# Two graph-attention layers followed by a top-two mixture-of-experts feed-forward

A Trainium2 kernel in raw Bass, and a series of changes to it. Each change is traced through the code, then its result is given.

Five engine programs run in one block and are ordered by semaphores alone. The graph part normalises tiles of 125 rows, counts edges into `cnt` with one-hot matmuls, and runs two attention layers with 4 heads and 1 head. Routed rows are then scattered by expert into `xs_d`, and a pipelined loop over `total` tiles (a run-time count of at most 27) handles 128 rows per tile. Per tile PE transposes `xs` and runs `mm1` and `mm2`, ACT keeps the transposes, applies Gelu and scales the second bias into `fb2g`, and DVE adds the biases and applies the gate. Pool gathers the current rows of `out` into `base`, DVE adds them into `yb`, and Pool scatters `yb` back, with `tg_kept`, `base_loaded`, `y_drained`, `y_ready` and `y_stored` counting tiles.

## The inputs

The reference program's inputs, by name, type and shape:

~~~text
x: float32 [1250, 768]
src: int32 [40000]
dst: int32 [40000]
L0_gnn_W1: float32 [768, 1024]
L0_gnn_a_src1: float32 [4, 256]
L0_gnn_a_dst1: float32 [4, 256]
L0_gnn_b1: float32 [1024]
L0_gnn_g1: float32 [1024]
L0_gnn_be1: float32 [1024]
L0_gnn_Wr1: float32 [768, 1024]
L0_gnn_br1: float32 [1024]
L0_gnn_W2: float32 [1024, 768]
L0_gnn_a_src2: float32 [1, 768]
L0_gnn_a_dst2: float32 [1, 768]
L0_gnn_b2: float32 [768]
L0_gnn_g2: float32 [768]
L0_gnn_be2: float32 [768]
L0_gnn_Wr2: float32 [1024, 768]
L0_gnn_br2: float32 [768]
L0_ffn_W1: float32 [8, 768, 384]
L0_ffn_b1: float32 [8, 384]
L0_ffn_W2: float32 [8, 384, 768]
L0_ffn_b2: float32 [8, 768]
L0_ffn_Wr: float32 [768, 8]
L0_ffn_br: float32 [8]
~~~

## The kernel

This version passes the check below. Parts that the changes do not touch are left out, as marked.

~~~python
from contextlib import ExitStack
import numpy as np
import concourse.bass as bass
from concourse import mybir
F32 = mybir.dt.float32
BF16 = mybir.dt.bfloat16
I32 = mybir.dt.int32
U32 = mybir.dt.uint32
I16 = mybir.dt.int16
U16 = mybir.dt.uint16
ALU = mybir.AluOpType
ACT = mybir.ActivationFunctionType
AX = mybir.AxisListType.X
ds = bass.ds
N, D = 1250, 768
TP, NT = 125, 10
H, HC = 4, 256
C1 = H * HC
NE = 40000
EG, CG, EK = 80, 4, 125
NCH = EG * CG
GC = 15
WD, NW = 50, 25
WIN = (1, 2, 2, 3, 3, 3, 3, 3, 3, 2)
KD, K1 = D // 128, C1 // 128
X2 = 2 * D
E, FI = 8, 384
KF = FI // 128
CAP = 1280
XR = D + 1 + E
NONE = 1 << 20
NEG = -1.0e30
EPS = 1e-5
SLOPE = 0.2
MAGIC = 12582912.0
CHUNKS = [(0, 4), (4, 4), (8, 2)]
XW = HC + 1
D2 = D // 2
DW = D2 + 1
HN = N // 2
HT = NT // 2
PASSES = 2 * H
EBUF = 4
LM = (5 * 512, 2 * 512)
# ... lines 45 to 47 left out
PAIR = ((0, 1), (2, 4), (5, 6))
ROUTE = (9, 18, 26, 34, 43, 51, 60, 69, 78)
class Chain:
    def __init__(self, eng, sem):
        self.eng, self.sem, self.base, self.n = eng, sem, 0, 0
    def link(self, ins):
        self.n += 1
        ins.then_inc(self.sem, 1)
        self.eng.wait_ge(self.sem, self.base + self.n)
    def enter(self, trip, per):
        self.kept = self.base + self.n
        self.per = per
        self.base, self.n = self.kept + trip * per, 0
    def leave(self, passes):
        assert self.n == self.per, (self.n, self.per)
        self.base, self.n = self.kept + passes * self.per, 0
def gnn_ffn(nc, x, src, dst, W1, a_src1, a_dst1, b1, g1, be1, Wr1, br1, W2, a_src2, a_dst2, b2, g2, be2, Wr2,
            br2, F1, fb1, F2, fb2, Fr, fbr, out):
    res1_d = nc.dram_tensor("res1_d", (NT, TP, C1), F32, kind="Internal").ap()
    xr_d = nc.dram_tensor("xr_d", (NT, TP, D), F32, kind="Internal").ap()
    adm_d = nc.dram_tensor("adm_d", (2, H, NT, TP), F32, kind="Internal").ap()
    xs_d = nc.dram_tensor("xs_d", (E * CAP, XR), F32, kind="Internal").ap()
    out_t = out.rearrange("(t p) d -> t p d", p=TP)
    with ExitStack() as ctx:
        def region(name, words):
            return ctx.enter_context(nc.sbuf_tensor(name, [128, words], F32))
        def sem(name):
            return ctx.enter_context(nc.semaphore(name))
        RX = region("RX", NT * D)
        RW1 = region("RW1", KD * 2 * C1)
        RC = region("RC", NT * N // 2)
        RW2X = region("RW2X", K1 * X2 + NT * H * XW)
        RW2 = RW2X[:, 0:K1 * X2]
        RXL = RW2X[:, K1 * X2:K1 * X2 + NT * H * XW]
        RB = region("RB", 3 * C1 + 16)
        RK = region("RK", 1324)
        def carver(reg):
            at = [0]
            def take(words, rows=128):
                v = reg[0:rows, at[0]:at[0] + words]
                at[0] += words
                assert at[0] <= reg.shape[1], (at[0], reg.shape)
                return v
            return take
        def r3(v, a):
            return v.rearrange("p (a b) -> p a b", a=a)
# ... lines 94 to 117 left out
        iota8 = k(8, TP)
        base8 = k(8, TP)
        ix8 = k(8, TP).bitcast(U32)
        ixf = k(8, TP)
        oh = r3(k(2 * 8, TP), 2)
        ohs = k(8, TP)
        acum = k(8, TP)
        posn = k(8, TP)
        jnk8 = k(8, TP)
        posf = k(2, TP)
        fbr_bc = k(8, TP)
        nmx = k(2, TP)
        gsum = k(2, TP)
        gex = r3(k(2 * 8, TP), 2)
        lgk = r3(k(2 * 8, TP), 2)
        tok = k(NT, TP).bitcast(I32)
        wr_sb = r3(k(KD * E), KD)
        xall = r3(RX[0:TP, :], NT)
        xTt = [r3(RX[:, t * D:t * D + KD * TP], KD) for t in range(NT)]
        w1s = r3(RW1[:, 0:KD * C1], KD)
        wr1s = r3(RW1[:, KD * C1:2 * KD * C1], KD)
        xl = RXL[0:TP, :].rearrange("p (t h c) -> p t h c", t=NT, h=H)
        cnt = RC[0:TP, :].bitcast(U16).rearrange("p (m d) -> p m d", m=NT)
        abc = r3(RXL[:, 8 * H * XW:8 * H * XW + 2 * C1], 2)
        xn = [RB[0:TP, i * D:(i + 1) * D] for i in range(2)]
# ... lines 143 to 199 left out
        xr = [c(D, TP), RB[0:TP, 2 * D:3 * D]]
        xfr = [c(XR, TP), RB[0:TP, 3 * D:3 * D + XR]]
        as2_bc = c(N, TP)
        e2b = as2_bc
        hb2 = [c(D, TP)]
        bia2 = r3(RB[0:TP, 0:2 * D], 2)
        WE = KD * FI + KF * D
        WRING = 4
        wbuf = RW2X[:, 0:WRING * WE]
        d = carver(RXL[:, s0:NT * H * XW])
        pos_all = r3(d(NT * 2, TP).bitcast(U32), NT)
        mx8 = d(8, TP)
        pausep = d(5, 1)
        pausea = d(1, 1)
        cnt_f = d(8, 1)
        n_f = d(8, 1)
        incl = d(8, 1)
        one8 = d(8, 1)
        jump = d(8, 1)
        iota32 = d(32, 1)
        slot_f = r3(d(4 * 32, 1), 4)
        slot_i = r3(d(4 * 32, 1).bitcast(I32), 4)
        iscr2 = d(32, 1).bitcast(I32)
        past = r3(d(32 * (E - 1), 1), 32)
        hops = r3(d(32 * (E - 1), 1), 32)
        xfT = r3(d(KD * TP), KD)
        hb2.append(d(D, TP))
        f = carver(RW1)
        xs = f(XR)
        xsT = r3(f(KD * 128), KD)
        gb = f(FI)
        hT = r3(f(KF * 128), KF)
        ya = f(D)
        yb = f(D)
        base = f(D)
        fb2g = f(D)
        TR = 4
        tgr = f(TR * (1 + E))
        tgr_i = tgr.bitcast(I32)
        gate_now = f(1)
        tok_g = f(1).bitcast(I32)
        tok_s = f(1).bitcast(I32)
        fb1_bc = f(E * FI)
        fb2_bc = RC[:, 0:E * D]
        PSA = ctx.enter_context(nc.psum_tensor("PSA", [128, 8 * 512], F32))
        ps = [PSA[:, i * 512:(i + 1) * 512] for i in range(8)]
        ld_x0 = sem("ld_x0")
        ld_x = sem("ld_x")
        ld_e = sem("ld_e")
        ld_a = sem("ld_a")
        ld_w1 = [sem(f"ld_w1_{j}") for j in range(2)]
        ld_wr1 = sem("ld_wr1")
        ld_br1 = sem("ld_br1")
        ident_ready = sem("ident_ready")
        tabs_ready = sem("tabs_ready")
        consts = sem("consts")
        dve_own = sem("dve_own")
        pool_own = sem("pool_own")
        edges_ready = sem("edges_ready")
        edges_turned = sem("edges_turned")
# ... lines 260 to 348 left out
        ld_fb = sem("ld_fb")
        xs_loaded = sem("xs_loaded")
        xs_turned = sem("xs_turned")
        xs_kept = sem("xs_kept")
        mm1_done = sem("mm1_done")
        h_added = sem("h_added")
        h_ready = sem("h_ready")
        h_turned = sem("h_turned")
        h_kept = sem("h_kept")
        mm2_done = sem("mm2_done")
        y_ready = sem("y_ready")
        y_stored = sem("y_stored")
        gate_arg = sem("gate_arg")
        gate_exp = sem("gate_exp")
        tg_kept = sem("tg_kept")
        gate_set = sem("gate_set")
        tok_ready = sem("tok_ready")
        y_drained = sem("y_drained")
        base_loaded = sem("base_loaded")
        bias_ready = sem("bias_ready")
        block = ctx.enter_context(nc.Block())
        def step_wait(eng, i):
            p, m = divmod(i, NT)
            if m == NT - 1:
                eng.wait_ge(tile_done, HT * (p + 1))
            else:
                eng.wait_ge(row_step, (NT - 1) * p + m + 1)
        def rows(eng, o, i, s):
            eng.dma_start(o[0:112], i[0:112]).then_inc(s, 16)
            eng.dma_start(o[112:TP], i[112:TP]).then_inc(s, 16)
        @block.sync
        def _(sp):
# ... lines 381 to 387 left out
            rows(sp, xall[:, 1:NT, :], x_t[1:NT].rearrange("t p d -> p t d"), ld_x)
            sp.dma_start(abc[:, 0, :], a_src1.rearrange("h c -> (h c)")[None, :].to_broadcast([128, C1])).then_inc(ld_a, 16)
            sp.dma_start(abc[:, 1, :], a_dst1.rearrange("h c -> (h c)")[None, :].to_broadcast([128, C1])).then_inc(ld_a, 16)
            sp.dma_start(wr1s, Wr1.rearrange("(k p) c -> p k c", p=128)).then_inc(ld_wr1, 16)
            def zero_rows(rows_d, i):
                sp.dma_start(rows_d.rearrange("(p a) d -> p a d", p=128)[:, 8 * i:8 * i + 8, :],
                             zrow[:, None, :].to_broadcast([128, 8, XR])).then_inc(xs_zeroed, 16)
            sp.wait_ge(consts, 1)
            for t in range(NT):
# ... lines 397 to 405 left out
            for h in range(1, H):
                for half in range(2):
                    sp.dma_start(rrow[h].rearrange("p (e q d) -> p e q d", e=2, q=2)[:, half],
                                 adm_d[:, h].rearrange("q t d -> q (t d)")[None, :, half * HN:(half + 1) * HN]
                                 .to_broadcast([TP, 2, HN])).then_inc(rrow_loaded[h], 16)
            sp.dma_start(wr_sb, Fr.rearrange("(k p) e -> p k e", p=128)).then_inc(ld_wr, 16)
            sp.dma_start(fbr_bc, fbr[None, :].to_broadcast([TP, E])).then_inc(ld_wr, 16)
            sp.dma_start(off2, be2[None, :].to_broadcast([TP, D])).then_inc(ld_off, 16)
            sp.wait_ge(tile_done, HT * 2)
            sp.dma_start(w2s, W2.rearrange("(k p) c -> p k c", p=128)).then_inc(ld_w2, 16)
            sp.wait_ge(xs_zeroed, NT * 16)
            for m, w in enumerate((b1, g1, be1)):
                sp.dma_start(bia[:, m, :], w[None, :].to_broadcast([TP, C1])).then_inc(ld_bias, 16)
            sp.wait_ge(tile_done, HT * 6)
            sp.dma_start(br1_bc, br1[None, :].to_broadcast([TP, C1])).then_inc(ld_br1, 16)
            rows(sp, rsb, res1_d[0], res_loaded)
            sp.wait_ge(tile_done, HT * PASSES)
            sp.dma_start(xin, br2[None, :].to_broadcast([TP, D])).then_inc(ld_off, 16)
            for m, w in enumerate((a_src2, a_dst2)):
                sp.dma_start(a2bc[:, m].rearrange("p c w -> p (c w)"), w.to_broadcast([TP, D])).then_inc(ld_a2, 16)
            sp.dma_start(wr2s, Wr2.rearrange("(k p) c -> p k c", p=128)).then_inc(ld_wr2, 16)
            def store_xr(t):
                sp.wait_ge(xr_ready, t + 1)
                rows(sp, xr_d[t], stg[t % 2], xr_stored[t % 2])
            def load_x(t):
                rows(sp, xin, x_t[t], x_loaded)
# ... lines 432 to 445 left out
            for m, w in enumerate((b2, g2)):
                sp.dma_start(bia2[:, m, :], w[None, :].to_broadcast([TP, D])).then_inc(ld_d, 16)
            def load_expert(e):
                w0 = (e % WRING) * WE
                sp.dma_start(wbuf[:, w0:w0 + KD * FI].rearrange("p (k f) -> p k f", k=KD),
                             F1[e].rearrange("(k p) f -> p k f", p=128)).then_inc(w_in[e], 16)
                sp.dma_start(wbuf[:, w0 + KD * FI:w0 + WE].rearrange("p (k f) -> p k f", k=KF),
                             F2[e].rearrange("(k p) f -> p k f", p=128)).then_inc(w_in[e], 16)
            def load_xr(t):
                rows(sp, xr[t % 2], xr_d[t], xr_loaded[t % 2])
# ... lines 456 to 461 left out
            sp.wait_ge(prob2_ready, NT)
            sp.dma_start(fb2_bc.rearrange("p (e f) -> p e f", e=E), fb2[None].to_broadcast([128, E, D])).then_inc(ld_fb, 16)
            for t in range(NT):
                if t == NT - 1:
                    sp.wait_ge(row2_done, NT)
                    sp.dma_start(fb1_bc.rearrange("p (e f) -> p e f", e=E),
                                 fb1[None].to_broadcast([128, E, FI])).then_inc(ld_fb, 16)
                sp.wait_ge(x1_ready, t + 1)
                rows(sp, out_t[t], xr[t % 2], x1_stored[t % 2])
# ... lines 471 to 477 left out
            sp.wait_ge(rows_sent, 32 * NT)
            sp.dma_start(xs, xs_d[0:128, :]).then_inc(xs_loaded, 16)
            load_expert(2)
            load_expert(3)
# ... lines 482 to 492 left out
        def _(pool):
# ... lines 494 to 539 left out
            for i in range(2):
                pool.wait_ge(xr_stored[i], 32 * HT)
            own.link(g.iota(iscr2, pattern=[[1, 32]], base=0, channel_multiplier=0))
            own.link(g.tensor_copy(iota32, iscr2))
            own.link(g.memset(one8, 1.0))
            pool.wait_ge(xs_zeroed, NT * 16)
            def scatter(t):
                if t:
                    pool.wait_ge(rows_sent, 32 * t)
                pool.wait_ge(pos_ready, t + 1)
                for m in range(2):
                    g.indirect_dma_start(out=xs_d, out_offset=bass.IndirectOffsetOnAxis(ap=pos_all[:, t, m:m + 1], axis=0),
                                         in_=xfr[t % 2], in_offset=None).then_inc(rows_sent, 16)
            for t in range(NT):
                for m in range(2):
                    pool.wait_ge(var_ready, 2 * NT + 2 * t + m + 1)
                    g.tensor_tensor(rstd, veps, mhalf, ALU.pow).then_inc(rstd_ready, 1)
                if t:
                    scatter(t - 1)
            scatter(NT - 1)
            pool.wait_ge(slots_ready, 1)
            for i in range(2):
                pool.wait_ge(x1_stored[i], 32 * HT)
            def hold(i):
                g.tensor_tensor(pausep[:, i:i + 1], one8[:, 0:1], one8[:, 0:1], ALU.mult)
            def ring(n):
                return pool.snap((n % TR) * (1 + E), min_val=0, max_val=(TR - 1) * (1 + E))
            def get_rows():
                g.indirect_dma_start(out=base, out_offset=None, in_=out,
                                     in_offset=bass.IndirectOffsetOnAxis(ap=tok_g, axis=0), bounds_check=last_row,
                                     oob_is_err=False).then_inc(base_loaded, 16)
            def put_rows():
                g.indirect_dma_start(out=out, out_offset=bass.IndirectOffsetOnAxis(ap=tok_s, axis=0), in_=yb,
                                     in_offset=None, bounds_check=last_row, oob_is_err=False).then_inc(y_stored, 16)
            total = pool.value_load(slot_i[0:1, 2, 7:8], min_val=1, max_val=27)
            last_row = pool.to_reg(N - 1)
            pool.wait_ge(tg_kept, 1)
            g.tensor_copy(tok_g, tgr_i[:, 0:1])
            g.tensor_copy(tok_s, tgr_i[:, 0:1]).then_inc(tok_ready, 2)
            pool.wait_ge(tok_ready, 2)
            get_rows()
            with pool.Fori(1, total) as n:
                at = ring(n)
                before = pool.value_load(slot_i[0:1, 3, ds(n, 1)], min_val=16, max_val=16 * 27)
                pool.wait_ge(tok_ready, n * 2)
                pool.wait_ge(tg_kept, n + 1)
                pool.wait_ge(y_ready, n)
                hold(0)
                put_rows()
                g.tensor_copy(tok_g, tgr_i[:, ds(at, 1)]).then_inc(tok_ready, 1)
                pool.wait_ge(tok_ready, n * 2 + 1)
                pool.wait_ge(y_stored, before)
                hold(1)
                get_rows()
                pool.wait_ge(y_stored, n * 16)
                hold(2)
                g.tensor_copy(tok_s, tgr_i[:, ds(at, 1)]).then_inc(tok_ready, 1)
            pool.wait_ge(tok_ready, total * 2)
            pool.wait_ge(y_ready, total)
            hold(3)
            put_rows()
            pool.wait_ge(y_stored, total * 16)
            hold(4)
        @block.vector
        def _(dve):
            v = nc.vector
            own = Chain(dve, dve_own)
            def norm_stats(t):
                for m in range(2):
                    own.link(v.bn_stats(bst[:, m, :], xall[:, t, m * (D // 2):(m + 1) * (D // 2)]))
                v.memset(pause, 0.0)
                own.link(v.bn_aggr(mv, bst))
                v.tensor_scalar(veps, mv[:, 1:2], EPS, None, ALU.add).then_inc(var_ready, 1)
            def norm_apply(t):
                dve.wait_ge(rstd_ready, t + 1)
                if t >= 2:
                    dve.wait_ge(xt_turned, t - 1)
                v.tensor_scalar(xn[t % 2], xall[:, t, :], mv[:, 0:1], rstd, ALU.subtract, ALU.mult).then_inc(xn_ready, 1)
# ... lines 618 to 629 left out
            v.tensor_tensor(gbc, ones[0:EG, None, 0:NW].to_broadcast([EG, 2 * CG, NW]),
                            gmm[:, :, None].to_broadcast([EG, 2 * CG, NW]), ALU.mult).then_inc(edges_ready, 1)
            dve.wait_ge(edges_turned, 1)
            v.tensor_copy(qT[:, 0:NCH].rearrange("p (g c) -> p c g", c=CG), r3(ps[4][0:TP, 0:NCH], CG))
# ... lines 634 to 661 left out
            def window(w):
# ... lines 663 to 667 left out
                with dve.Fori(0, trips) as r:
                    dve.wait_ge(onehot_free[b], dve.snap(off + r + 1))
                    g0 = dve.snap(r * GC + lo).with_bounds(min_val=0, max_val=NCH - 1)
                    for c in range(GC):
# ... lines 672 to 676 left out
            def wa1_part(k0, k1):
                for i in range(k0 * 2 * H, k1 * 2 * H):
                    kk, m, h = i // (2 * H), i // H % 2, i % H
                    if i >= 3:
                        dve.wait_ge(wa1_step, i - 2)
                    v.tensor_tensor_reduce(
                        out=jnk[:, i % 3, :], in0=w1s[:, kk, h * HC:(h + 1) * HC], in1=abc[:, m, h * HC:(h + 1) * HC],
                        scale=1.0, scalar=0.0, op0=ALU.mult, op1=ALU.add,
                        accum_out=wa1[:, kk, m * H + h:m * H + h + 1]).then_inc(wa1_step, 1)
# ... lines 686 to 723 left out
            def join(i):
                dve.wait_ge(exp_ready, i + 1)
                e = ering[:, i % EBUF]
                v.tensor_tensor(e[:, 0], e[:, 0], e[:, 1], ALU.max).then_inc(exp_joined, 1)
            def weigh(i):
                p, m = divmod(i, NT)
                dve.wait_ge(exp_joined, i + 1)
                e = ering[:, i % EBUF, 0]
                v.scalar_tensor_tensor(e, e, 2.0, cnt[:, m, (p % 2) * HN:(p % 2 + 1) * HN], ALU.min,
                                       ALU.mult).then_inc(prob_ready, 1)
# ... lines 734 to 747 left out
            def ln_stats(t):
                for m in range(2):
                    own.link(v.bn_stats(bst[:, m, :], hn[t % 2][:, m * 512:(m + 1) * 512]))
                v.memset(pause, 0.0)
                own.link(v.bn_aggr(mv, bst))
                v.tensor_scalar(veps, mv[:, 1:2], EPS, None, ALU.add).then_inc(var_ready, 1)
            def ln_norm(t):
                dve.wait_ge(rstd_ready, NT + t + 1)
                own.link(v.tensor_scalar(hn[t % 2], hn[t % 2], mv[:, 0:1], rstd, ALU.subtract, ALU.mult))
                own.link(v.tensor_tensor(hn[t % 2], hn[t % 2], bia[:, 1, :], ALU.mult))
            def ln_out(t):
                own.link(v.tensor_tensor(hn[t % 2], hn[t % 2], bia[:, 2, :], ALU.add))
                if t == 0:
                    dve.wait_ge(ld_br1, 16)
                dve.wait_ge(res_loaded, 32 * (t + 1))
                own.link(v.scalar_tensor_tensor(hn[t % 2], hn[t % 2], 0.0, rsb, ALU.max, ALU.add))
                v.tensor_tensor(hn[t % 2], hn[t % 2], br1_bc, ALU.add).then_inc(h1_ready, 1)
# ... lines 765 to 772 left out
            def as2(t):
                dve.wait_ge(proj_kept, 2 * t + 2)
                for m, col in enumerate((as2c, ad2c)):
                    last = v.tensor_tensor_reduce(
                        out=jas2[:, t % 2, m],
                        in0=xl2[:, t, :, 0:D2], in1=a2bc[:, m], scale=1.0, scalar=0.0, op0=ALU.mult, op1=ALU.add,
                        accum_out=col[:, t:t + 1])
                last.then_inc(as2_ready, 1)
# ... lines 781 to 790 left out
            def ln_tile(t):
                ln_scale(t)
                ln_stats(t)
                ln_norm(t)
                ln_out(t)
# ... lines 796 to 825 left out
            for m in range(NT):
                dve.wait_ge(exp2_ready, m + 1)
                v.tensor_tensor(p2[m], p2[m], e2b, ALU.max).then_inc(exp2_joined, 1)
                dve.wait_ge(exp2_joined, m + 1)
                v.scalar_tensor_tensor(p2[m], p2[m], 2.0, cnt[:, m, :], ALU.min, ALU.mult).then_inc(prob2_ready, 1)
                if m == 2:
                    res_out(NT - 1)
            def d_stats(row):
                for m in range(2):
                    own.link(v.bn_stats(bst[:, m, :], row[:, m * D2:(m + 1) * D2]))
                v.memset(pause, 0.0)
                own.link(v.bn_aggr(mv, bst))
                v.tensor_scalar(veps, mv[:, 1:2], EPS, None, ALU.add).then_inc(var_ready, 1)
# ... lines 839 to 850 left out
            def d_x1(t):
                b = t % 2
                own.link(v.scalar_tensor_tensor(hb2[b], hb2[b], mv[:, 0:1], bia2[:, 1, :], ALU.subtract, ALU.mult))
                dve.wait_ge(rstd_ready, 2 * NT + 2 * t + 1)
                dve.wait_ge(xr_loaded[b], 32 * (t // 2 + 1))
                v.scalar_tensor_tensor(xr[b], hb2[b], rstd, xr[b], ALU.mult, ALU.add).then_inc(x1_ready, 1)
                dve.wait_ge(x1_ready, t + 1)
                d_stats(xr[b])
            def d_xf(t):
                b = t % 2
                dve.wait_ge(rstd_ready, 2 * NT + 2 * t + 2)
                if t >= 2:
                    dve.wait_ge(rows_sent, 32 * (t - 1))
                    dve.wait_ge(xf_turned, t - 1)
                v.tensor_scalar(xfr[b][:, 0:D], xr[b], mv[:, 0:1], rstd, ALU.subtract, ALU.mult).then_inc(xf_ready, 1)
# ... lines 866 to 905 left out
            own.link(v.tensor_copy(cnt_f, ps[7][0:1, 0:8]))
            own.link(v.tensor_scalar(n_f, cnt_f, 1.0 / 128, 127.0 / 128 - 0.498, ALU.mult, ALU.add))
            own.link(v.tensor_scalar(n_f, n_f, MAGIC, -MAGIC, ALU.add, ALU.add))
            own.link(v.tensor_scalar(n_f, n_f, 1.0, None, ALU.max))
            own.link(v.tensor_tensor_scan(incl, one8, n_f, 0.0, ALU.mult, ALU.add))
            own.link(v.tensor_scalar(jump, n_f, -128.0, float(CAP), ALU.mult, ALU.add))
            own.link(v.tensor_tensor(past, iota32[:, :, None].to_broadcast([1, 32, E - 1]),
                                     incl[:, None, 0:E - 1].to_broadcast([1, 32, E - 1]), ALU.is_ge))
            own.link(v.tensor_tensor(hops, past, jump[:, None, 0:E - 1].to_broadcast([1, 32, E - 1]), ALU.mult))
            v.tensor_reduce(slot_f[:, 0, :], past, AX, ALU.add)
            own.link(v.tensor_reduce(slot_f[:, 1, :], hops, AX, ALU.add))
            own.link(v.scalar_tensor_tensor(slot_f[:, 1, :], iota32, 128.0, slot_f[:, 1, :], ALU.mult, ALU.add))
            own.link(v.tensor_scalar(slot_f[:, 1, :], slot_f[:, 1, :], float(E * CAP - 128), None, ALU.min))
            own.link(v.tensor_tensor(hops, past, n_f[:, None, 0:E - 1].to_broadcast([1, 32, E - 1]), ALU.mult))
            own.link(v.tensor_reduce(slot_f[:, 3, :], hops, AX, ALU.add))
            own.link(v.tensor_scalar(slot_f[:, 3, :], slot_f[:, 3, :], 1.0, 16.0, ALU.max, ALU.mult))
            own.link(v.tensor_copy(slot_f[:, 2, 0:8], incl))
            own.link(v.tensor_scalar(slot_f[:, 2, 8:9], incl[:, 7:8], -1.0, None, ALU.add))
            v.tensor_copy(slot_i, slot_f).then_inc(slots_ready, 1)
            dve.wait_ge(slots_ready, 1)
            def expert(n):
                return dve.value_load(slot_i[0:1, 0, ds(n, 1)], min_val=0, max_val=E - 1)
            def add_b1(n):
                if isinstance(n, int) and n == 0:
                    e = 0
                else:
                    e = expert(n)
                dve.wait_ge(mm1_done, n + 1)
                if not (isinstance(n, int) and n == 0):
                    dve.wait_ge(h_turned, n)
                v.tensor_tensor(gb, ps[2][:, 0:FI], fb1_bc[:, ds(e * FI, FI)], ALU.add).then_inc(h_added, 1)
            def add_b2(n):
                dve.wait_ge(mm2_done, n + 1)
                dve.wait_ge(bias_ready, n + 1)
                dve.wait_ge(y_ready, n)
                for m in range(2):
                    last = v.scalar_tensor_tensor(ya[:, m * 384:(m + 1) * 384], ps[4 + m][:, 0:384], gate_now,
                                                  fb2g[:, m * 384:(m + 1) * 384], ALU.mult, ALU.add)
                last.then_inc(y_drained, 1)
                dve.wait_ge(y_drained, n + 1)
                dve.wait_ge(base_loaded, n * 16 + 16)
                dve.wait_ge(y_stored, n * 16)
                v.tensor_tensor(yb, ya, base, ALU.add).then_inc(y_ready, 1)
            dve.wait_ge(ld_fb, 32)
            total = dve.value_load(slot_i[0:1, 2, 7:8], min_val=1, max_val=27)
            add_b1(0)
            with dve.Fori(1, total) as n:
                add_b1(n)
                add_b2(n - 1)
            add_b2(dve.value_load(slot_i[0:1, 2, 8:9], min_val=0, max_val=26))
        @block.scalar
        def _(act):
            s = nc.scalar
            def xt_keep(t):
                act.wait_ge(xt_turned, t + 1)
                s.copy(xTt[t][:, 0:4, :].rearrange("p a b -> p (a b)"), ps[6][:, 0:4 * TP]).then_inc(xt_ready, 1)
                s.copy(xTt[t][:, 4:6, :].rearrange("p a b -> p (a b)"), ps[7][:, 0:2 * TP]).then_inc(xt_ready, 1)
            def dense_keep(t, j):
                act.wait_ge(dense_done, 2 * t + j + 1)
                s.copy(xl[:, t, 2 * j:2 * j + 2, 0:HC], r3(ps[j][0:TP, :], 2)).then_inc(dense_act, 1)
            def hist_keep(w):
                act.wait_ge(hist_done, w + 1)
                s.copy(cnt[:, :, w * WD:(w + 1) * WD], r3(ps[2 + w % 2][0:TP, 0:NT * WD], NT)).then_inc(hist_kept, 1)
            def small_keep(t):
                act.wait_ge(small_done, t + 1)
                s.copy(as_ad[:, t, :], ps[5][0:TP, 400:408]).then_inc(small_kept, 1)
            xt_keep(0)
            w = 0
# ... lines 974 to 986 left out
            def mask(t):
                if t == 0:
                    act.wait_ge(hist_kept, NW)
                else:
                    act.wait_ge(lm_done, t)
                s.activation(lmt, cnt[:, :, t * TP:(t + 1) * TP], ACT.Relu, bias=ones[0:TP, 0:1],
                             scale=-1.0).then_inc(lmt_ready, 1)
            def res_keep(n):
                t, j = divmod(n, 2)
                act.wait_ge(res1_done, n + 1)
                if t and j == 0:
                    act.wait_ge(res1_stored, 32 * t)
                s.copy(rst[:, j * 512:(j + 1) * 512], ps[j][0:TP, :]).then_inc(res1_kept, 1)
            act.wait_ge(dense_act, 2 * NT)
            mask(0)
            res_keep(0)
            res_keep(1)
            for h in range(H):
                for c, (b0, nb) in enumerate(CHUNKS):
                    i = 3 * h + c
                    act.wait_ge(asb_done, i + 1)
                    s.copy(as_bc[:, h, b0 * TP:(b0 + nb) * TP], ps[2 + i % 3][0:TP, 0:nb * TP]).then_inc(asb_kept, 1)
                if h == 0:
                    mask(1)
# ... lines 1011 to 1016 left out
            def rrow_keep(c):
                act.wait_ge(rrow_done, c + 1)
                s.copy(rrow[0][:, c * 500:(c + 1) * 500], ps[5 + c % 3][0:TP, 0:500]).then_inc(rrow_kept, 1)
            def exps(p, m):
                h, i = p // 2, p * NT + m
# ... lines 1022 to 1032 left out
            def hb_keep(p, i):
                n = HT * p + i
                act.wait_ge(tile_done, n + 1)
                s.copy(hb[:, (p % 2) * HT + i, p // 2, :], ps[n % 7][0:TP, 0:XW]).then_inc(hb_kept, 1)
            def h1_keep(t):
                for m in range(2):
                    act.wait_ge(h1_turned, 2 * t + m + 1)
                    s.copy(h1T[t % 3][:, 4 * m:4 * m + 4, :], r3(ps[5 + m][:, 0:4 * TP], 4)).then_inc(h1_kept, 1)
            def proj_keep(t):
                for m in range(2):
                    act.wait_ge(proj_done, 2 * t + m + 1)
                    s.copy(xl2[:, t, m, 0:D2], ps[m][0:TP, 0:D2]).then_inc(proj_kept, 1)
            for c in range(5):
                rrow_keep(c)
            res_keep(NT + 3)
            act.wait_ge(adm_turned, 1)
            s.copy(admT, ps[7][0:2 * H * NT, 0:TP]).then_inc(admT_ready, 1)
            for i in range(EBUF):
                exps(0, i)
# ... lines 1052 to 1070 left out
            def mask2(t):
                if t >= 2:
                    act.wait_ge(lm2_done, t - 1)
                s.activation(lmt2[:, t % 2], cnt[:, :, t * TP:(t + 1) * TP], ACT.Relu, bias=ones[0:TP, 0:1],
                             scale=-1.0).then_inc(lmt2_ready, 1)
# ... lines 1076 to 1078 left out
            for c, (b0, nb) in enumerate(CHUNKS):
                act.wait_ge(asb2_done, c + 1)
                s.copy(as2_bc[:, b0 * TP:(b0 + nb) * TP], ps[c][0:TP, 0:nb * TP]).then_inc(asb2_kept, 1)
            for t in range(2, NT):
                mask2(t)
            for c in range(5):
                act.wait_ge(rrow2_done, c + 1)
                s.copy(r2row[:, c * 500:(c + 1) * 500], ps[RR2[c]][0:TP, 0:500]).then_inc(rrow2_kept, 1)
            act.wait_ge(rrow2_kept, 5)
            for m in range(NT):
# ... lines 1089 to 1094 left out
            for t in range(NT):
                act.wait_ge(xf_turned, t + 1)
                s.copy(xfT[:, 0:4, :], r3(ps[3][:, 0:4 * TP], 4)).then_inc(xf_kept, 1)
                s.copy(xfT[:, 4:6, :], r3(ps[7][:, 0:2 * TP], 2)).then_inc(xf_kept, 1)
                act.wait_ge(gate_arg, t + 1)
                s.activation(gex[:, t % 2, :], lgk[:, t % 2, :], ACT.Exp, bias=nmx[:, t % 2:t % 2 + 1],
                             accum_out=gsum[:, t % 2:t % 2 + 1]).then_inc(gate_exp, 1)
            def tg_at(n):
                if isinstance(n, int):
                    return (n % TR) * (1 + E)
                return act.snap((n % TR) * (1 + E), min_val=0, max_val=(TR - 1) * (1 + E))
            def xs_keep(n):
                act.wait_ge(xs_turned, n + 1)
                if not (isinstance(n, int) and n == 0):
                    act.wait_ge(mm1_done, n)
                s.copy(xsT[:, 0:4, :], r3(ps[0][:, 0:512], 4)).then_inc(xs_kept, 1)
                s.copy(xsT[:, 4:6, :], r3(ps[1][:, 0:256], 2)).then_inc(xs_kept, 1)
                at = tg_at(n)
                s.copy(tgr[:, ds(at, 1 + E)].bitcast(I32), xs[:, D:XR].bitcast(I32)).then_inc(tg_kept, 1)
            def load_xs(n):
                row = act.value_load(slot_i[0:1, 1, ds(n, 1)], min_val=0, max_val=E * CAP - 128)
                act.wait_ge(xs_turned, n)
                act.wait_ge(tg_kept, n)
                act.dma_start(xs, xs_d[ds(row, 128), :]).then_inc(xs_loaded, 16)
            def bias2(n):
                e = act.value_load(slot_i[0:1, 0, ds(n, 1)], min_val=0, max_val=E - 1)
                at = act.snap(tg_at(n) + e + 1, min_val=1, max_val=TR * (1 + E) - 1)
                if not (isinstance(n, int) and n == 0):
                    act.wait_ge(y_drained, n)
                act.wait_ge(tg_kept, n + 1)
                s.copy(gate_now, tgr[:, ds(at, 1)]).then_inc(gate_set, 1)
                act.wait_ge(gate_set, n + 1)
                s.activation(fb2g, fb2_bc[:, ds(e * D, D)], ACT.Copy, scale=gate_now).then_inc(bias_ready, 1)
            def gelu(n):
                act.wait_ge(h_added, n + 1)
                s.activation(gb, gb, ACT.Gelu).then_inc(h_ready, 1)
            def h_keep(n):
                act.wait_ge(h_turned, n + 1)
                if not (isinstance(n, int) and n == 0):
                    act.wait_ge(mm2_done, n)
                s.copy(hT, r3(ps[3][:, 0:FI], KF)).then_inc(h_kept, 1)
            xs_keep(0)
            act.wait_ge(slots_ready, 1)
            total = act.value_load(slot_i[0:1, 2, 7:8], min_val=1, max_val=27)
            load_xs(1)
            gelu(0)
            xs_keep(1)
            load_xs(2)
            h_keep(0)
            with act.Fori(1, total) as n:
                gelu(n)
                bias2(n - 1)
                xs_keep(n + 1)
                load_xs(n + 2)
                h_keep(n)
            bias2(act.value_load(slot_i[0:1, 2, 8:9], min_val=0, max_val=26))
            act.wait_ge(xs_loaded, act.snap(total * 16 + 32))
            s.copy(pausea, one8[:, 0:1])
        @block.tensor
        def _(pe):
            mm = nc.tensor.matmul
            tr = nc.tensor.transpose
            idt = ident[0:TP, 0:TP]
            def turn_x(t):
                pe.wait_ge(xn_ready, t + 1)
                if t:
                    pe.wait_ge(xt_ready, 2 * t)
                for kk in range(KD):
                    last = tr(ps[6 + kk // 4][:, (kk % 4) * TP:(kk % 4 + 1) * TP], xn[t % 2][:, kk * 128:(kk + 1) * 128], idt)
                last.then_inc(xt_turned, 1)
            def dense(t, j):
                if t == 0:
                    pe.wait_ge(ld_w1[j], 16)
                else:
                    pe.wait_ge(dense_act, 2 * t - 1 + j)
                for kk in range(KD):
                    last = mm(ps[j][0:TP, :], xTt[t][:, kk, :], w1s[:, kk, j * 512:(j + 1) * 512], start=(kk == 0),
                              stop=(kk == KD - 1))
                last.then_inc(dense_done, 1)
            def small(t):
                if t == 0:
                    pe.wait_ge(wa1_ready, 1)
                else:
                    pe.wait_ge(small_kept, t)
                for kk in range(KD):
                    last = mm(ps[5][0:TP, 400:408], xTt[t][:, kk, :], wa1[:, kk, :], start=(kk == 0), stop=(kk == KD - 1))
                last.then_inc(small_done, 1)
            def hist(w):
# ... lines 1183 to 1190 left out
                with pe.Fori(0, trips) as r:
                    pe.wait_ge(onehot_ready[b], pe.snap(off + r + 1))
                    for c in range(GC):
                        last = mm(hp, ohq[:, b, c * TP:(c + 1) * TP], ohk[:, b, c, :], start=False, stop=False,
# ... lines 1195 to 1235 left out
            def spread(out, col):
                return mm(out, col.to_broadcast([TP, TP]), idt, start=True, stop=True)
            def mask_turn(t, lm0, src):
                for m in range(NT):
                    c0 = lm0 + m * TP
                    cut = min(TP, -c0 % 512)
                    for n0, n1 in ((0, cut), (cut, TP)):
                        if n1 > n0:
                            last = mm(PSA[0:TP, c0 + n0:c0 + n1], src[:, m, :], negib[:, n0:n1], start=True, stop=True)
                return last
# ... lines 1246 to 1281 left out
            def rrow_turn(h, c):
                bank = 5 + c % 3
                if c >= 3:
                    pe.wait_ge(rrow_kept, c - 2)
                for n in range(4):
                    half, q, i = (4 * c + n) // 10, (4 * c + n) // 5 % 2, (4 * c + n) % 5
                    last = spread(ps[bank][0:TP, n * TP:(n + 1) * TP], adm[:, q, h, half * HT + i:half * HT + i + 1])
                last.then_inc(rrow_done, 1)
# ... lines 1290 to 1403 left out
            def d_logits(t):
                pe.wait_ge(xf_kept, 2 * t + 2)
                for kk in range(KD):
                    last = mm(ps[7][0:TP, 256:264], xfT[:, kk, :], wr_sb[:, kk, :], start=(kk == 0), stop=(kk == KD - 1))
                last.then_inc(router_done, 1)
            def d_rank(t):
                pe.wait_ge(top_ready, t + 1)
                mm(ps[7][0:TP, 272:280], upper[0:TP, :], ohs, start=True, stop=False)
                mm(ps[7][0:TP, 272:280], ones[0:TP, 0:TP], acum, start=False, stop=True).then_inc(rank_done, 1)
            pe.wait_ge(ones2_ready, 1)
            pe.wait_ge(rrow2_kept, 5)
# ... lines 1415 to 1435 left out
            def expert(n):
                return pe.value_load(slot_i[0:1, 0, ds(n, 1)], min_val=0, max_val=E - 1)
            def xs_turn(n):
                pe.wait_ge(xs_loaded, 16 * (n + 1))
                if not (isinstance(n, int) and n == 0):
                    pe.wait_ge(xs_kept, 2 * n)
                for kk in range(KD):
                    last = tr(ps[kk // 4][:, (kk % 4) * 128:(kk % 4 + 1) * 128], xs[:, kk * 128:(kk + 1) * 128], ident)
                last.then_inc(xs_turned, 1)
            def mm1(n):
                e = 0 if isinstance(n, int) and n == 0 else expert(n)
                w0 = 0 if isinstance(n, int) and n == 0 else pe.snap((e % WRING) * WE, min_val=0, max_val=(WRING - 1) * WE)
                pe.wait_ge(w_ready, e + 1)
                pe.wait_ge(xs_kept, 2 * n + 2)
                if not (isinstance(n, int) and n == 0):
                    pe.wait_ge(h_added, n)
                for kk in range(KD):
                    last = mm(ps[2][:, 0:FI], xsT[:, kk, :], wbuf[:, ds(w0 + kk * FI, FI)], start=(kk == 0),
                              stop=(kk == KD - 1))
                last.then_inc(mm1_done, 1)
            def mm2(n):
                e = expert(n)
                w0 = pe.snap((e % WRING) * WE + KD * FI, min_val=0, max_val=WRING * WE)
                pe.wait_ge(h_kept, n + 1)
                if not (isinstance(n, int) and n == 0):
                    pe.wait_ge(y_drained, n)
                for kk in range(KF):
                    for c in range(2):
                        last = mm(ps[4 + c][:, 0:384], hT[:, kk, :], wbuf[:, ds(w0 + kk * D + c * 384, 384)],
                                  start=(kk == 0), stop=(kk == KF - 1))
                last.then_inc(mm2_done, 1)
            def h_turn(n):
                pe.wait_ge(h_ready, n + 1)
                if not (isinstance(n, int) and n == 0):
                    pe.wait_ge(h_kept, n)
                for kk in range(KF):
                    last = tr(ps[3][:, kk * 128:(kk + 1) * 128], gb[:, kk * 128:(kk + 1) * 128], ident)
                last.then_inc(h_turned, 1)
            xs_turn(0)
            mm1(0)
            pe.wait_ge(slots_ready, 1)
            total = pe.value_load(slot_i[0:1, 2, 7:8], min_val=1, max_val=27)
            xs_turn(1)
            h_turn(0)
            with pe.Fori(1, total) as n:
                mm1(n)
                xs_turn(n + 1)
# ... lines 1483 to 1485 left out
_INS = ["x", "src", "dst", "L0_gnn_W1", "L0_gnn_a_src1", "L0_gnn_a_dst1", "L0_gnn_b1", "L0_gnn_g1", "L0_gnn_be1",
# ... lines 1487 to 1489 left out
def kernel(**inputs):
# ... lines 1491 to 1494 left out
    for name in _INS:
        a = np.ascontiguousarray(inputs[name])
        arrays[f"in_{name}"] = a
        args.append(nc.dram_tensor(f"in_{name}", a.shape, mybir.dt.from_np(a.dtype), kind="ExternalInput").ap())
    args.append(nc.dram_tensor("out_0", (N, D), F32, kind="ExternalOutput").ap())
# ... lines 1500 to 1503 left out
~~~

## The check

Each version is built for the chip and then run in the instruction-level simulator with its race detector on. The run must end, and the outputs must be finite and agree with the reference within bounds. A version can fail by a data race (a PSUM bank conflict among them), a semaphore race, a deadlock, NaN or inf, wrong values, a read of memory that it has not written, or a refusal by the build. The simulator fills memory that was never written with NaN and refuses most reads of bytes that still belong to an earlier tile.

## Change 1, to the kernel above

~~~diff
--- before.py
+++ after.py
@@ -209,7 +209,7 @@
         d = carver(RXL[:, s0:NT * H * XW])
         pos_all = r3(d(NT * 2, TP).bitcast(U32), NT)
         mx8 = d(8, TP)
-        pausep = d(5, 1)
+        pausep = d(1, 1)
         pausea = d(1, 1)
         cnt_f = d(8, 1)
         n_f = d(8, 1)
@@ -560,46 +560,36 @@
             pool.wait_ge(slots_ready, 1)
             for i in range(2):
                 pool.wait_ge(x1_stored[i], 32 * HT)
-            def hold(i):
-                g.tensor_tensor(pausep[:, i:i + 1], one8[:, 0:1], one8[:, 0:1], ALU.mult)
-            def ring(n):
-                return pool.snap((n % TR) * (1 + E), min_val=0, max_val=(TR - 1) * (1 + E))
-            def get_rows():
+            def get_rows(n):
+                at = 0
+                if not (isinstance(n, int) and n == 0):
+                    at = pool.snap((n % TR) * (1 + E), min_val=0, max_val=(TR - 1) * (1 + E))
+                    before = pool.value_load(slot_i[0:1, 3, ds(n, 1)], min_val=16, max_val=16 * 27)
+                pool.wait_ge(tg_kept, n + 1)
+                g.tensor_copy(tok_g, tgr_i[:, ds(at, 1)]).then_inc(tok_ready, 1)
+                pool.wait_ge(tok_ready, 2 * n + 1)
+                if not (isinstance(n, int) and n == 0):
+                    pool.wait_ge(y_stored, before)
                 g.indirect_dma_start(out=base, out_offset=None, in_=out,
                                      in_offset=bass.IndirectOffsetOnAxis(ap=tok_g, axis=0), bounds_check=last_row,
                                      oob_is_err=False).then_inc(base_loaded, 16)
-            def put_rows():
+                if not (isinstance(n, int) and n == 0):
+                    pool.wait_ge(y_stored, n * 16)
+                g.tensor_copy(tok_s, tgr_i[:, ds(at, 1)]).then_inc(tok_ready, 1)
+                pool.wait_ge(tok_ready, 2 * n + 2)
+            def put_rows(n):
+                pool.wait_ge(y_ready, n + 1)
                 g.indirect_dma_start(out=out, out_offset=bass.IndirectOffsetOnAxis(ap=tok_s, axis=0), in_=yb,
                                      in_offset=None, bounds_check=last_row, oob_is_err=False).then_inc(y_stored, 16)
             total = pool.value_load(slot_i[0:1, 2, 7:8], min_val=1, max_val=27)
             last_row = pool.to_reg(N - 1)
-            pool.wait_ge(tg_kept, 1)
-            g.tensor_copy(tok_g, tgr_i[:, 0:1])
-            g.tensor_copy(tok_s, tgr_i[:, 0:1]).then_inc(tok_ready, 2)
-            pool.wait_ge(tok_ready, 2)
-            get_rows()
+            get_rows(0)
             with pool.Fori(1, total) as n:
-                at = ring(n)
-                before = pool.value_load(slot_i[0:1, 3, ds(n, 1)], min_val=16, max_val=16 * 27)
-                pool.wait_ge(tok_ready, n * 2)
-                pool.wait_ge(tg_kept, n + 1)
-                pool.wait_ge(y_ready, n)
-                hold(0)
-                put_rows()
-                g.tensor_copy(tok_g, tgr_i[:, ds(at, 1)]).then_inc(tok_ready, 1)
-                pool.wait_ge(tok_ready, n * 2 + 1)
-                pool.wait_ge(y_stored, before)
-                hold(1)
-                get_rows()
-                pool.wait_ge(y_stored, n * 16)
-                hold(2)
-                g.tensor_copy(tok_s, tgr_i[:, ds(at, 1)]).then_inc(tok_ready, 1)
-            pool.wait_ge(tok_ready, total * 2)
-            pool.wait_ge(y_ready, total)
-            hold(3)
-            put_rows()
+                put_rows(n - 1)
+                get_rows(n)
+            put_rows(pool.value_load(slot_i[0:1, 2, 8:9], min_val=0, max_val=26))
             pool.wait_ge(y_stored, total * 16)
-            hold(4)
+            own.link(g.tensor_tensor(pausep, one8[:, 0:1], one8[:, 0:1], ALU.mult))
         @block.vector
         def _(dve):
             v = nc.vector
~~~

The Pool tail is regrouped into `get_rows(n)` and `put_rows(n)`, the `hold` instructions go, and one linked write to `pausep` ends it. Two things are to be checked: whether `tok_g` and `tok_s` are rewritten only after the indirect DMA that reads them has finished, and whether each indirect DMA is ordered behind its waits on `y_ready` and `y_stored` without a `hold` between.

In trip n Pool runs `put_rows(n - 1)` and then `get_rows(n)`. The former waits for `y_ready` at n, which DVE posts behind `dve.wait_ge(base_loaded, n * 16 + 16)`, for tile n - 1 a wait for 16n. All n gathers have landed before `tok_g` is rewritten. The copy into `tok_s` stands behind `pool.wait_ge(y_stored, n * 16)`, the full count of the n scatters that read it.

The Trainium skill's page "DMA: Bandwidth & Descriptors" states that semaphore waits happen on the issuing sequencer before dispatch, so a wait holds the DMA behind it without an engine instruction between. The scatter of tile n - 1 follows `tok_ready` at 2n and `y_ready` at n. The gather of tile n follows `tok_ready` at 2n + 1 and `y_stored` at `before`.

`before` is 16 times the tiles of earlier experts, with a floor of 16, so it never exceeds the 16n that n issued scatters post. Since `get_rows(n)` also waits for 16n, one scatter is in flight at a time and partial counts cannot mix. `total * 16` closes the last scatter.

Verdict: it passes the check.

Result: the version passed the check.

## Change 2, on top of change 1

~~~diff
--- before.py
+++ after.py
@@ -210,7 +210,6 @@
         pos_all = r3(d(NT * 2, TP).bitcast(U32), NT)
         mx8 = d(8, TP)
         pausep = d(1, 1)
-        pausea = d(1, 1)
         cnt_f = d(8, 1)
         n_f = d(8, 1)
         incl = d(8, 1)
@@ -237,8 +236,7 @@
         tgr = f(TR * (1 + E))
         tgr_i = tgr.bitcast(I32)
         gate_now = f(1)
-        tok_g = f(1).bitcast(I32)
-        tok_s = f(1).bitcast(I32)
+        tok_now = f(1).bitcast(I32)
         fb1_bc = f(E * FI)
         fb2_bc = RC[:, 0:E * D]
         PSA = ctx.enter_context(nc.psum_tensor("PSA", [128, 8 * 512], F32))
@@ -362,9 +360,7 @@
         gate_exp = sem("gate_exp")
         tg_kept = sem("tg_kept")
         gate_set = sem("gate_set")
-        tok_ready = sem("tok_ready")
-        y_drained = sem("y_drained")
-        base_loaded = sem("base_loaded")
+        tok_kept = sem("tok_kept")
         bias_ready = sem("bias_ready")
         block = ctx.enter_context(nc.Block())
         def step_wait(eng, i):
@@ -560,34 +556,24 @@
             pool.wait_ge(slots_ready, 1)
             for i in range(2):
                 pool.wait_ge(x1_stored[i], 32 * HT)
-            def get_rows(n):
-                at = 0
-                if not (isinstance(n, int) and n == 0):
-                    at = pool.snap((n % TR) * (1 + E), min_val=0, max_val=(TR - 1) * (1 + E))
-                    before = pool.value_load(slot_i[0:1, 3, ds(n, 1)], min_val=16, max_val=16 * 27)
+            def keep_tok(n):
+                at = pool.snap((n % TR) * (1 + E), min_val=0, max_val=(TR - 1) * (1 + E))
                 pool.wait_ge(tg_kept, n + 1)
-                g.tensor_copy(tok_g, tgr_i[:, ds(at, 1)]).then_inc(tok_ready, 1)
-                pool.wait_ge(tok_ready, 2 * n + 1)
-                if not (isinstance(n, int) and n == 0):
-                    pool.wait_ge(y_stored, before)
-                g.indirect_dma_start(out=base, out_offset=None, in_=out,
-                                     in_offset=bass.IndirectOffsetOnAxis(ap=tok_g, axis=0), bounds_check=last_row,
-                                     oob_is_err=False).then_inc(base_loaded, 16)
                 if not (isinstance(n, int) and n == 0):
                     pool.wait_ge(y_stored, n * 16)
-                g.tensor_copy(tok_s, tgr_i[:, ds(at, 1)]).then_inc(tok_ready, 1)
-                pool.wait_ge(tok_ready, 2 * n + 2)
-            def put_rows(n):
+                g.tensor_copy(tok_now, tgr_i[:, ds(at, 1)]).then_inc(tok_kept, 1)
+                pool.wait_ge(tok_kept, n + 1)
+            def add_rows(n):
                 pool.wait_ge(y_ready, n + 1)
-                g.indirect_dma_start(out=out, out_offset=bass.IndirectOffsetOnAxis(ap=tok_s, axis=0), in_=yb,
-                                     in_offset=None, bounds_check=last_row, oob_is_err=False).then_inc(y_stored, 16)
+                g.indirect_dma_start(out=out, out_offset=bass.IndirectOffsetOnAxis(ap=tok_now, axis=0), in_=yb,
+                                     in_offset=None, bounds_check=N - 1, oob_is_err=False,
+                                     compute_op=ALU.add).then_inc(y_stored, 16)
             total = pool.value_load(slot_i[0:1, 2, 7:8], min_val=1, max_val=27)
-            last_row = pool.to_reg(N - 1)
-            get_rows(0)
+            keep_tok(0)
+            add_rows(0)
             with pool.Fori(1, total) as n:
-                put_rows(n - 1)
-                get_rows(n)
-            put_rows(pool.value_load(slot_i[0:1, 2, 8:9], min_val=0, max_val=26))
+                keep_tok(n)
+                add_rows(n)
             pool.wait_ge(y_stored, total * 16)
             own.link(g.tensor_tensor(pausep, one8[:, 0:1], one8[:, 0:1], ALU.mult))
         @block.vector
@@ -906,9 +892,6 @@
             own.link(v.tensor_reduce(slot_f[:, 1, :], hops, AX, ALU.add))
             own.link(v.scalar_tensor_tensor(slot_f[:, 1, :], iota32, 128.0, slot_f[:, 1, :], ALU.mult, ALU.add))
             own.link(v.tensor_scalar(slot_f[:, 1, :], slot_f[:, 1, :], float(E * CAP - 128), None, ALU.min))
-            own.link(v.tensor_tensor(hops, past, n_f[:, None, 0:E - 1].to_broadcast([1, 32, E - 1]), ALU.mult))
-            own.link(v.tensor_reduce(slot_f[:, 3, :], hops, AX, ALU.add))
-            own.link(v.tensor_scalar(slot_f[:, 3, :], slot_f[:, 3, :], 1.0, 16.0, ALU.max, ALU.mult))
             own.link(v.tensor_copy(slot_f[:, 2, 0:8], incl))
             own.link(v.tensor_scalar(slot_f[:, 2, 8:9], incl[:, 7:8], -1.0, None, ALU.add))
             v.tensor_copy(slot_i, slot_f).then_inc(slots_ready, 1)
@@ -927,15 +910,11 @@
             def add_b2(n):
                 dve.wait_ge(mm2_done, n + 1)
                 dve.wait_ge(bias_ready, n + 1)
-                dve.wait_ge(y_ready, n)
+                dve.wait_ge(y_stored, n * 16)
                 for m in range(2):
-                    last = v.scalar_tensor_tensor(ya[:, m * 384:(m + 1) * 384], ps[4 + m][:, 0:384], gate_now,
+                    last = v.scalar_tensor_tensor(yb[:, m * 384:(m + 1) * 384], ps[4 + m][:, 0:384], gate_now,
                                                   fb2g[:, m * 384:(m + 1) * 384], ALU.mult, ALU.add)
-                last.then_inc(y_drained, 1)
-                dve.wait_ge(y_drained, n + 1)
-                dve.wait_ge(base_loaded, n * 16 + 16)
-                dve.wait_ge(y_stored, n * 16)
-                v.tensor_tensor(yb, ya, base, ALU.add).then_inc(y_ready, 1)
+                last.then_inc(y_ready, 1)
             dve.wait_ge(ld_fb, 32)
             total = dve.value_load(slot_i[0:1, 2, 7:8], min_val=1, max_val=27)
             add_b1(0)
@@ -1110,7 +1089,7 @@
                 e = act.value_load(slot_i[0:1, 0, ds(n, 1)], min_val=0, max_val=E - 1)
                 at = act.snap(tg_at(n) + e + 1, min_val=1, max_val=TR * (1 + E) - 1)
                 if not (isinstance(n, int) and n == 0):
-                    act.wait_ge(y_drained, n)
+                    act.wait_ge(y_ready, n)
                 act.wait_ge(tg_kept, n + 1)
                 s.copy(gate_now, tgr[:, ds(at, 1)]).then_inc(gate_set, 1)
                 act.wait_ge(gate_set, n + 1)
@@ -1139,7 +1118,7 @@
                 h_keep(n)
             bias2(act.value_load(slot_i[0:1, 2, 8:9], min_val=0, max_val=26))
             act.wait_ge(xs_loaded, act.snap(total * 16 + 32))
-            s.copy(pausea, one8[:, 0:1])
+            s.copy(gate_now[0:1], one8[0:1, 0:1])
         @block.tensor
         def _(pe):
             mm = nc.tensor.matmul
@@ -1448,7 +1427,7 @@
                 w0 = pe.snap((e % WRING) * WE + KD * FI, min_val=0, max_val=WRING * WE)
                 pe.wait_ge(h_kept, n + 1)
                 if not (isinstance(n, int) and n == 0):
-                    pe.wait_ge(y_drained, n)
+                    pe.wait_ge(y_ready, n)
                 for kk in range(KF):
                     for c in range(2):
                         last = mm(ps[4 + c][:, 0:384], hT[:, kk, :], wbuf[:, ds(w0 + kk * D + c * 384, 384)],
~~~

The gather into `base` and the add in `add_b2` give way to an accumulating indirect DMA from `yb` into `out`, and ACT's closing copy now writes `gate_now[0:1]`. Two things are to be checked: whether each accumulating DMA has landed before the next touches `out`, and whether every read of `gate_now` has finished before that closing copy writes it.

In each trip Pool runs `keep_tok(n)` and then `add_rows(n)`. `keep_tok(n)` contains `pool.wait_ge(y_stored, n * 16)`, and each accumulating DMA adds 16, so DMAs 0 to n - 1 have posted their full count before DMA n is issued. `pool.wait_ge(x1_stored[i], 32 * HT)` covers the earlier stores to `out`. This place holds.

For the last tile, ACT reads `gate_now` as the scale of `s.activation(fb2g, fb2_bc[:, ds(e * D, D)], ACT.Copy, scale=gate_now)`, which posts `bias_ready`. Between it and `s.copy(gate_now[0:1], one8[0:1, 0:1])` stands only `act.wait_ge(xs_loaded, act.snap(total * 16 + 32))`. That counts transfers: one from SP, two before the ACT loop, total - 1 in it, all issued ahead of the closing `bias2`. It says nothing about the activation, so the copy overwrites partition 0 of `gate_now` with no order against that read.

DVE's read in the last `add_b2` is a second fault: on a chip row 0 can get the gate 1.0. That read starts only after `bias_ready`, so the activation's read is met first.

Verdict: it fails with a data race.

Result: the version failed with a data race.

~~~text
RaceCondition: Single-core race (core 0)
WRITE(RW1) without proper synchronization with prior op READ(RW1) which is Activation instruction #635, but this WRITE is only synchronized with Activation instructions through #634.
Prior Instruction I-7191 : ACT Activation out=[dt.float32@RW1_set+4617:[[12288, 128], [1, 768]]] in=[dt.float32@RC_set:R[Activation_tmp_7189][[6250, 128], [1, 768]], 0, dt.float32@RW1_set+5421:[[12288, 128], [1, 1]], 0] func=ActivationFunctionType.Copy  update:S[bias_ready]++1
Current Instruction I-7197 : ACT TensorCopy wait:S[xs_loaded]>=R[Activation_tmp_7194] out=[dt.float32@RW1_set+5421:[[12288, 1], [1, 1]]] in=[dt.float32@RW2X_set+20041:[[22568, 1], [1, 1]]] 
~~~

## Change 3, on top of change 1

~~~diff
--- before.py
+++ after.py
@@ -210,7 +210,6 @@
         pos_all = r3(d(NT * 2, TP).bitcast(U32), NT)
         mx8 = d(8, TP)
         pausep = d(1, 1)
-        pausea = d(1, 1)
         cnt_f = d(8, 1)
         n_f = d(8, 1)
         incl = d(8, 1)
@@ -237,8 +236,7 @@
         tgr = f(TR * (1 + E))
         tgr_i = tgr.bitcast(I32)
         gate_now = f(1)
-        tok_g = f(1).bitcast(I32)
-        tok_s = f(1).bitcast(I32)
+        tok_now = f(1).bitcast(I32)
         fb1_bc = f(E * FI)
         fb2_bc = RC[:, 0:E * D]
         PSA = ctx.enter_context(nc.psum_tensor("PSA", [128, 8 * 512], F32))
@@ -362,9 +360,6 @@
         gate_exp = sem("gate_exp")
         tg_kept = sem("tg_kept")
         gate_set = sem("gate_set")
-        tok_ready = sem("tok_ready")
-        y_drained = sem("y_drained")
-        base_loaded = sem("base_loaded")
         bias_ready = sem("bias_ready")
         block = ctx.enter_context(nc.Block())
         def step_wait(eng, i):
@@ -560,36 +555,23 @@
             pool.wait_ge(slots_ready, 1)
             for i in range(2):
                 pool.wait_ge(x1_stored[i], 32 * HT)
-            def get_rows(n):
-                at = 0
-                if not (isinstance(n, int) and n == 0):
-                    at = pool.snap((n % TR) * (1 + E), min_val=0, max_val=(TR - 1) * (1 + E))
-                    before = pool.value_load(slot_i[0:1, 3, ds(n, 1)], min_val=16, max_val=16 * 27)
+            def keep_tok(n):
+                at = pool.snap((n % TR) * (1 + E), min_val=0, max_val=(TR - 1) * (1 + E))
                 pool.wait_ge(tg_kept, n + 1)
-                g.tensor_copy(tok_g, tgr_i[:, ds(at, 1)]).then_inc(tok_ready, 1)
-                pool.wait_ge(tok_ready, 2 * n + 1)
-                if not (isinstance(n, int) and n == 0):
-                    pool.wait_ge(y_stored, before)
-                g.indirect_dma_start(out=base, out_offset=None, in_=out,
-                                     in_offset=bass.IndirectOffsetOnAxis(ap=tok_g, axis=0), bounds_check=last_row,
-                                     oob_is_err=False).then_inc(base_loaded, 16)
-                if not (isinstance(n, int) and n == 0):
-                    pool.wait_ge(y_stored, n * 16)
-                g.tensor_copy(tok_s, tgr_i[:, ds(at, 1)]).then_inc(tok_ready, 1)
-                pool.wait_ge(tok_ready, 2 * n + 2)
-            def put_rows(n):
+                own.link(g.tensor_copy(tok_now, tgr_i[:, ds(at, 1)]))
+            def add_rows(n):
                 pool.wait_ge(y_ready, n + 1)
-                g.indirect_dma_start(out=out, out_offset=bass.IndirectOffsetOnAxis(ap=tok_s, axis=0), in_=yb,
-                                     in_offset=None, bounds_check=last_row, oob_is_err=False).then_inc(y_stored, 16)
+                g.indirect_dma_start(out=out, out_offset=bass.IndirectOffsetOnAxis(ap=tok_now, axis=0), in_=yb,
+                                     in_offset=None, bounds_check=N - 1, oob_is_err=False,
+                                     compute_op=ALU.add).then_inc(y_stored, 16)
             total = pool.value_load(slot_i[0:1, 2, 7:8], min_val=1, max_val=27)
-            last_row = pool.to_reg(N - 1)
-            get_rows(0)
+            keep_tok(0)
+            add_rows(0)
             with pool.Fori(1, total) as n:
-                put_rows(n - 1)
-                get_rows(n)
-            put_rows(pool.value_load(slot_i[0:1, 2, 8:9], min_val=0, max_val=26))
+                pool.wait_ge(y_stored, n * 16)
+                keep_tok(n)
+                add_rows(n)
             pool.wait_ge(y_stored, total * 16)
-            own.link(g.tensor_tensor(pausep, one8[:, 0:1], one8[:, 0:1], ALU.mult))
         @block.vector
         def _(dve):
             v = nc.vector
@@ -906,9 +888,6 @@
             own.link(v.tensor_reduce(slot_f[:, 1, :], hops, AX, ALU.add))
             own.link(v.scalar_tensor_tensor(slot_f[:, 1, :], iota32, 128.0, slot_f[:, 1, :], ALU.mult, ALU.add))
             own.link(v.tensor_scalar(slot_f[:, 1, :], slot_f[:, 1, :], float(E * CAP - 128), None, ALU.min))
-            own.link(v.tensor_tensor(hops, past, n_f[:, None, 0:E - 1].to_broadcast([1, 32, E - 1]), ALU.mult))
-            own.link(v.tensor_reduce(slot_f[:, 3, :], hops, AX, ALU.add))
-            own.link(v.tensor_scalar(slot_f[:, 3, :], slot_f[:, 3, :], 1.0, 16.0, ALU.max, ALU.mult))
             own.link(v.tensor_copy(slot_f[:, 2, 0:8], incl))
             own.link(v.tensor_scalar(slot_f[:, 2, 8:9], incl[:, 7:8], -1.0, None, ALU.add))
             v.tensor_copy(slot_i, slot_f).then_inc(slots_ready, 1)
@@ -927,15 +906,11 @@
             def add_b2(n):
                 dve.wait_ge(mm2_done, n + 1)
                 dve.wait_ge(bias_ready, n + 1)
-                dve.wait_ge(y_ready, n)
+                dve.wait_ge(y_stored, n * 16)
                 for m in range(2):
-                    last = v.scalar_tensor_tensor(ya[:, m * 384:(m + 1) * 384], ps[4 + m][:, 0:384], gate_now,
+                    last = v.scalar_tensor_tensor(yb[:, m * 384:(m + 1) * 384], ps[4 + m][:, 0:384], gate_now,
                                                   fb2g[:, m * 384:(m + 1) * 384], ALU.mult, ALU.add)
-                last.then_inc(y_drained, 1)
-                dve.wait_ge(y_drained, n + 1)
-                dve.wait_ge(base_loaded, n * 16 + 16)
-                dve.wait_ge(y_stored, n * 16)
-                v.tensor_tensor(yb, ya, base, ALU.add).then_inc(y_ready, 1)
+                last.then_inc(y_ready, 1)
             dve.wait_ge(ld_fb, 32)
             total = dve.value_load(slot_i[0:1, 2, 7:8], min_val=1, max_val=27)
             add_b1(0)
@@ -1110,7 +1085,7 @@
                 e = act.value_load(slot_i[0:1, 0, ds(n, 1)], min_val=0, max_val=E - 1)
                 at = act.snap(tg_at(n) + e + 1, min_val=1, max_val=TR * (1 + E) - 1)
                 if not (isinstance(n, int) and n == 0):
-                    act.wait_ge(y_drained, n)
+                    act.wait_ge(y_ready, n)
                 act.wait_ge(tg_kept, n + 1)
                 s.copy(gate_now, tgr[:, ds(at, 1)]).then_inc(gate_set, 1)
                 act.wait_ge(gate_set, n + 1)
@@ -1138,8 +1113,6 @@
                 load_xs(n + 2)
                 h_keep(n)
             bias2(act.value_load(slot_i[0:1, 2, 8:9], min_val=0, max_val=26))
-            act.wait_ge(xs_loaded, act.snap(total * 16 + 32))
-            s.copy(pausea, one8[:, 0:1])
         @block.tensor
         def _(pe):
             mm = nc.tensor.matmul
@@ -1448,7 +1421,7 @@
                 w0 = pe.snap((e % WRING) * WE + KD * FI, min_val=0, max_val=WRING * WE)
                 pe.wait_ge(h_kept, n + 1)
                 if not (isinstance(n, int) and n == 0):
-                    pe.wait_ge(y_drained, n)
+                    pe.wait_ge(y_ready, n)
                 for kk in range(KF):
                     for c in range(2):
                         last = mm(ps[4 + c][:, 0:384], hT[:, kk, :], wbuf[:, ds(w0 + kk * D + c * 384, 384)],
~~~

An accumulating indirect DMA from `yb` into `out` replaces gather and add, `keep_tok` orders its copy with `own.link`, and the closing ACT and Pool instructions go. Two things are to be checked: whether the last `load_xs` transfers into `xs` may go without a final wait on `xs_loaded`, and whether `own.link` inside `pool.Fori` makes every trip wait for its own write of `tok_now`.

SP sends one load of `xs`, ACT two before its loop and total - 1 in it, so `xs_loaded` ends at 16 * (total + 2). The last `xs_turn(n + 1)`, at n = total - 1, waits for 16 * (total + 1). The removed `act.wait_ge(xs_loaded, act.snap(total * 16 + 32))` covered the final 16. Its removal leaves the last transfer without a wait, which can matter only when the program ends.

`Chain.link` counts `self.n` while the program is built and waits for `self.base + self.n`. Let `keep_tok(0)` take the value k. The loop body is built once, without `own.enter`, so its wait is for k + 1 in every trip. In trip 1 the copy itself raises `pool_own` to k + 1. In trip 2 the count already stands there, the wait passes at once, and `add_rows(2)` reads `tok_now` with its write unordered.

`n_f` is at least 1 for each of eight experts, so trip 2 exists. `y_ready` comes from DVE behind `mm2_done`, `bias_ready` and `y_stored`, none of which this copy posts. The Trainium skill's GPSIMD page says that consecutive Pool instructions are no barrier.

Verdict: it fails with a data race.

Result: the version failed with a data race.

~~~text
RaceCondition: Single-core race (core 0)
READ(RW1) without proper synchronization with prior op WRITE(RW1) which is Pool instruction #103, but this READ is only synchronized with Pool instructions through #101.
Prior Instruction I-611 :  PL TensorCopy out=[dt.int32@RW1_set+5422:[[12288, 128], [1, 1]]] in=[dt.int32@RW1_set:R[Pool_tmp_620][[12288, 128], [1, 1]]]  update:S[pool_own]++1
Current Instruction I-626 :  PL DMACopy out=[dt.float32@out_0_set:[[768, 1250], [1, 768]]] in=[dt.float32@RW1_set+3081:[[12288, 128], [1, 768]], dt.int32@RW1_set+5422:[[12288, 128], [1, 1]], R[Pool_val_1249_624]] queue=qPoolDynamic mode=Copy oob_is_err=False cce_op=AluOpType.add single_packet=False ant_dge_precooked=False  update:S[y_stored]+=16
~~~

## Change 4, to the kernel above

~~~diff
--- before.py
+++ after.py
@@ -1120,7 +1120,7 @@
                 e = act.value_load(slot_i[0:1, 0, ds(n, 1)], min_val=0, max_val=E - 1)
                 at = act.snap(tg_at(n) + e + 1, min_val=1, max_val=TR * (1 + E) - 1)
                 if not (isinstance(n, int) and n == 0):
-                    act.wait_ge(y_drained, n)
+                    act.wait_ge(y_ready, n)
                 act.wait_ge(tg_kept, n + 1)
                 s.copy(gate_now, tgr[:, ds(at, 1)]).then_inc(gate_set, 1)
                 act.wait_ge(gate_set, n + 1)
~~~

The wait on `y_drained` in `bias2` becomes a wait on `y_ready` with the same count, while `mm2` keeps its wait on `y_drained`. Two things are to be checked: whether `y_ready` at n implies that `add_b2` has finished reading `gate_now` and `fb2g` for tile n - 1, and whether the chain from `tg_kept` through `get_rows` and `base_loaded` to `y_ready` avoids depending on a later ACT step.

`bias2(n)` rewrites `gate_now` and `fb2g`, which both `v.scalar_tensor_tensor` calls of `add_b2(n - 1)` read. The second call posts `y_drained`, and `dve.wait_ge(y_drained, n + 1)`, here a wait for n, stands in front of the `v.tensor_tensor` that posts `y_ready`. VectorE's queue is strict FIFO, so the first call reads before the second. Each tile adds one to each semaphore, so `y_ready` at n means that both calls have finished.

Beyond `y_drained` at n, the new wait requires `base_loaded` at 16n and `y_stored` at 16(n - 1). For n = 1 that is the gather ahead of Pool's loop, behind `tg_kept` at 1. For n = 2 it is Pool trip 1, behind `tg_kept` at 2, `y_ready` at 1 and `before`, which is 16 there and met by the `put_rows()` just issued.

`xs_keep(0)` and `xs_keep(1)` post those counts ahead of the ACT loop, while `bias2(1)` and `bias2(2)` stand in trips 2 and 3. In general tile n - 1 needs `xs_keep(n - 1)`, and ACT passes `xs_keep(n + 1)` before `bias2(n)`. The chain contains no later ACT step.

Verdict: it passes the check.

Result: the version passed the check.
